# A change to a kernel

A Trainium2 kernel in raw Bass. Each change is traced through the code before it is run; then its result is given, and at the end why.

## The inputs

The reference program's inputs, by name, type and shape:

~~~text
L0_attn_x: float32 [8, 512, 256]
L0_attn_Wq: float32 [256, 1024]
L0_attn_Wk: float32 [256, 256]
L0_attn_Wv: float32 [256, 256]
L0_attn_Wo: float32 [1024, 256]
L0_ffn_Wq: float32 [256, 256]
L0_ffn_bq: float32 [256]
L0_ffn_Wk: float32 [256, 256]
L0_ffn_bk: float32 [256]
L0_ffn_Wv: float32 [256, 256]
L0_ffn_bv: float32 [256]
L0_ffn_Wo: float32 [256, 256]
L0_ffn_bo: float32 [256]
L0_ffn_router_w: float32 [256, 1]
L0_ffn_router_b: float32 [1]
L0_ffn_W1: float32 [4, 256, 1024]
L0_ffn_b1: float32 [4, 1024]
L0_ffn_W2: float32 [4, 1024, 256]
L0_ffn_b2: float32 [4, 256]
L0_ffn_ln1_g: float32 [256]
L0_ffn_ln1_b: float32 [256]
L0_ffn_ln2_g: float32 [256]
L0_ffn_ln2_b: float32 [256]
~~~

## The kernel

This version passes the check below. Parts that the changes do not touch are left out, as marked.

~~~python
from contextlib import ExitStack
import concourse.bass as bass
from concourse import mybir
F32 = mybir.dt.float32
F32R = mybir.dt.float32r
BF16 = mybir.dt.bfloat16
I32 = mybir.dt.int32
ALU = mybir.AluOpType
ACT = mybir.ActivationFunctionType
AX = mybir.AxisListType
P = 128
B = 8
S = 512
D = 256
TT = S // P
KC = D // P
H = 16
EPS = 1e-5
HD = 64
# ... lines 20 to 25 left out
FF = 1024
NE = 4
TOK = 256
TILES = (B * S - NE) // TOK + NE
class Signal:
    def __init__(self, ctx, nc, name, per, credit=0, step=1):
        self.sem = ctx.enter_context(nc.semaphore(name))
        self.per, self.credit, self.step = per, credit, step
    def at(self, b, n):
        return b * (self.per * self.step) + (self.credit + n + 1) * self.step
    def grant(self, eng):
        eng.sem_inc(self.sem, self.credit * self.step)
class LayerNorm:
    def __init__(self, nc, ctx, name, count=TT, turns=1):
        def sb(what, shape):
            return ctx.enter_context(nc.sbuf_tensor(f"{name}_{what}", shape, F32))
        self.nc, self.count = nc, count
        self.stats, self.aggr = sb("stats", [P, count, 6]), sb("aggr", [P, count, 2])
        self.var_eps, self.rstd, self.power = (sb(what, [P, count]) for what in ("var_eps", "rstd", "power"))
        self.stats_done = Signal(ctx, nc, f"{name}_stats_done", count * turns)
        self.aggr_done = Signal(ctx, nc, f"{name}_aggr_done", count * turns)
        self.var_done = Signal(ctx, nc, f"{name}_var_done", turns)
        self.rstd_done = Signal(ctx, nc, f"{name}_rstd_done", turns)
        self.passed = ctx.enter_context(nc.semaphore(f"{name}_passed"))
        self.power_set = ctx.enter_context(nc.semaphore(f"{name}_power_set"))
# ... lines 51 to 57 left out
    def statistics(self, dve, b, src, turn=0):
        for t in range(self.count):
            self.nc.vector.bn_stats(self.stats[:, t, :], src[:, t, :]).then_inc(self.stats_done.sem, 1)
        for t in range(self.count):
            dve.wait_ge(self.stats_done.sem, self.stats_done.at(b, self.count * turn + t))
            dve.sem_inc(self.passed, 1)
# ... lines 64 to 67 left out
    def apply(self, dve, b, src, dst, applied, turn=0):
        dve.wait_ge(self.rstd_done.sem, self.rstd_done.at(b, turn))
        for t in range(self.count):
            self.nc.vector.tensor_scalar(dst[:, t, :], src[:, t, :], self.aggr[:, t, 0:1], self.rstd[:, t:t + 1],
                                         ALU.subtract, ALU.mult).then_inc(applied.sem, 1)
def rotary_attention_phase(nc, x, Wq, Wk, Wv, Wo, rope, slopes, slope_parts, key_rows, ident, place, sorted_z,
# ... lines 74 to 111 left out
    with ExitStack() as ctx:
        def sb(name, shape, dt=F32):
            return ctx.enter_context(nc.sbuf_tensor("a_" + name, shape, dt))
        def ps(name, shape):
            return ctx.enter_context(nc.psum_tensor("a_" + name, shape, F32))
        def sig(name, per, credit=0, step=1):
            return Signal(ctx, nc, "a_" + name, per, credit, step)
# ... lines 119 to 123 left out
        idn = sb("idn", [P, P])
# ... lines 125 to 155 left out
        staged = ctx.enter_context(nc.semaphore("a_staged"))
        loads = ctx.enter_context(nc.semaphore("a_loads"))
        wo_in = ctx.enter_context(nc.semaphore("a_wo_in"))
        slopes_set = ctx.enter_context(nc.semaphore("a_slopes_set"))
        rows_made = ctx.enter_context(nc.semaphore("a_rows_made"))
        alibi_made = ctx.enter_context(nc.semaphore("a_alibi_made"))
        passed = ctx.enter_context(nc.semaphore("a_passed"))
        ones_made = ctx.enter_context(nc.semaphore("a_ones_made"))
# ... lines 164 to 203 left out
        rows = x.rearrange("b (t p) d -> b p t d", p=P)
# ... lines 205 to 209 left out
        block = ctx.enter_context(nc.Block())
        @block.sync
        def _(sp):
            stored.grant(sp)
            sp.dma_start(xn[:, :, :], rows[0]).then_inc(x_in.sem, 16)
            sp.dma_start(idn[:, :], ident).then_inc(staged, 16)
            sp.dma_start(positions, key_rows[1].partition_broadcast(P)).then_inc(staged, 16)
            sp.dma_start(slope_cols, slopes.partition_broadcast(P)).then_inc(staged, 16)
            sp.dma_start(part_cols, slope_parts.partition_broadcast(P)).then_inc(staged, 16)
            sp.dma_start(const_rows, key_rows).then_inc(staged, 16)
            sp.dma_start(wkv[:, :, 0:KV * HD], Wk.rearrange("(c p) n -> p c n", p=P)).then_inc(loads, 16)
            sp.dma_start(wkv[:, :, KV * HD:], Wv.rearrange("(c p) n -> p c n", p=P)).then_inc(loads, 16)
            sp.dma_start(rope_t[:, :, :, :].rearrange("p k t n -> p (k t) n"),
                         rope.rearrange("k (t p) n -> p (k t) n", p=P)).then_inc(loads, 16)
            sp.dma_start(wq[:, :, :], Wq.rearrange("(c p) n -> p c n", p=P)).then_inc(loads, 16)
            heads = Wo.rearrange("(q e a d) n -> e a d q n", e=GRP, a=2, d=HALF)
            for e in range(GRP):
                for a in range(2):
                    sp.dma_start(wo[e * HALF:(e + 1) * HALF, :, a, :], heads[e, a]).then_inc(wo_in, 16)
            def batch(b, more):
                if more:
                    sp.wait_ge(xnT_ps.sem, xnT_ps.at(b, KC - 1))
                    sp.dma_start(xn[:, :, :], rows[b + 1]).then_inc(x_in.sem, 16)
                sp.wait_ge(stored.sem, stored.at(b, -1))
                sp.dma_start(acc[:, :, :], rows[b]).then_inc(res_in.sem, 16)
                sp.wait_ge(acc_done.sem, acc_done.at(b, 1))
                sp.dma_start(out_rows[b], acc[:, :, :]).then_inc(stored.sem, 16)
            passes(sp, batch)
            sp.wait_ge(stored.sem, stored.at(B - 1, 0))
        @block.gpsimd
        def _(pool):
# ... lines 241 to 258 left out
            def gather_fed(b):
                pool.wait_ge(fed_added.sem, fed_added.at(b, -1))
                pool.sem_inc(passed, 1)
                nc.gpsimd.tensor_copy(rows_of[:, :], place[:, bass.ds(b * TT, TT)]).then_inc(rows_known.sem, 1)
                pool.wait_ge(rows_known.sem, rows_known.at(b, 0))
                pool.sem_inc(passed, 1)
# ... lines 265 to 323 left out
        def _(act):
# ... lines 325 to 328 left out
            for g in range(KV):
                nc.scalar.copy(kB[HD:XR, g, :], const_rows).then_inc(rows_made, 1)
            act.wait_ge(rows_made, KV)
            def take_xnT(b):
                for c in range(KC):
                    act.wait_ge(xnT_ps.sem, xnT_ps.at(b, c))
                    nc.scalar.copy(xnT[:, c, :], psR[:, c, :]).then_inc(xnT_sb.sem, 1)
            def high_part(b, n):
                t, i, w = rotated(n)
                if i is None:
                    act.wait_ge(rot_half.sem, rot_half.at(b, n))
                    nc.scalar.copy(v[:, t, :], psS[:, n % 3, KV * HD:]).then_inc(v_done.sem, 1)
                act.wait_ge(rot_sum.sem, rot_sum.at(b, n))
                src = rot[:, n % 2, 0:w].rearrange("p (h d) -> p h d", d=HD)
                if i is None:
                    high = k_tok[:, t, :, 1:3, :]
                    src = src.unsqueeze(2).to_broadcast([P, KV, 2, HD])
                else:
                    high = q_tok[:, t, i * 8:i * 8 + 8, HD:2 * HD]
                nc.scalar.copy(high.bitcast(F32R), src).then_inc(hi_done.sem, 1)
            def take(b, kind, n):
                if kind == "K":
                    act.wait_ge(kT_ps.sem, kT_ps.at(b, 2 * n))
                    nc.scalar.copy(kA[:, n, :], psR[:, bank_of(kind, n), :]).then_inc(kA_done.sem, 1)
                elif kind == "L":
                    act.wait_ge(kT_ps.sem, kT_ps.at(b, 2 * n + 1))
                    nc.scalar.copy(kB[0:HD, n, :], psR[0:HD, bank_of(kind, n), :]).then_inc(kB_done.sem, 1)
                elif kind == "A":
                    act.wait_ge(qAT_ps.sem, qAT_ps.at(b, n))
                    nc.scalar.copy(qA[:, n % RG, :], psR[:, bank_of(kind, n), :]).then_inc(qA_done.sem, 1)
                elif kind == "B":
                    act.wait_ge(qBT_ps.sem, qBT_ps.at(b, n))
                    nc.scalar.copy(qB[:, n % RG, :], psR[0:XR, bank_of(kind, n), :]).then_inc(qB_done.sem, 1)
            def take_output(b, quad):
                act.wait_ge(pv_done.sem, pv_done.at(b, TT * quad + TT - 1))
                nc.scalar.copy(oT[:, quad, :, :], psO[:, :, :]).then_inc(o_taken.sem, 1)
            def take_sums(b, quad):
                act.wait_ge(sums_ps.sem, sums_ps.at(b, quad))
                act.wait_ge(rden_done.sem, rden_done.at(b, quad - 1))
                nc.scalar.copy(den[:, :], psD[:, :]).then_inc(den_taken.sem, 1)
# ... lines 369 to 402 left out
        def _(dve):
# ... lines 404 to 422 left out
            def low_part(b, n):
# ... lines 424 to 426 left out
                if i is None:
                    low, high = k_tok[:, t, :, 0, :], k_tok[:, t, :, 1, :]
                else:
                    hs = slice(i * 8, i * 8 + 8)
                    low, high = q_tok[:, t, hs, 0:HD], q_tok[:, t, hs, HD:2 * HD]
                nc.vector.tensor_tensor(low, src, high, ALU.subtract).then_inc(lo_done.sem, 1)
            def take_max(b, m):
# ... lines 434 to 436 left out
                dve.sem_inc(passed, 1)
# ... lines 438 to 496 left out
        def _(pe):
# ... lines 498 to 511 left out
            def project(b, n):
                t, i, w = rotated(n)
                if n == 0:
                    pe.wait_ge(xnT_sb.sem, xnT_sb.at(b, KC - 1))
# ... lines 516 to 620 left out
            def batch(b, more):
# ... lines 622 to 634 left out
                for part in range(2):
                    weigh(b, QUADS - 1, TT - 1, part)
# ... lines 637 to 640 left out
                    for n in range(2 * QUADS * TT):
                        project_output(b, n)
# ... lines 643 to 649 stand in the diff
    MQ = 2 * MP
    UQ = 8
# ... lines 652 to 654 left out
    with ExitStack() as ctx:
        def sb(name, shape, dt=F32):
            return ctx.enter_context(nc.sbuf_tensor("f_" + name, shape, dt))
        def ps(name, shape):
            return ctx.enter_context(nc.psum_tensor("f_" + name, shape, F32))
        def sig(name, per, credit=0, step=1):
            return Signal(ctx, nc, "f_" + name, per, credit, step)
        wqk = sb("wqk", [P, KC, 2 * D])
        wv = sb("wv", [P, KC, D])
        wo = sb("wo", [P, QUADS, D])
        bqk = sb("bqk", [P, 2 * D])
        bv, bo, g1, b1 = (sb(n, [P, D]) for n in ("bv", "bo", "g1", "b1"))
        idn = sb("idn", [P, P])
# ... lines 668 to 671 left out
        xnT = sb("xnT", [P, KC, S])
# ... lines 673 to 679 left out
        probs = sb("probs", [P, 8, 2, S])
        sums = sb("sums", [P, S])
# ... lines 682 to 687 stand in the diff
        loads = ctx.enter_context(nc.semaphore("f_loads"))
        wo_in = ctx.enter_context(nc.semaphore("f_wo_in"))
        zeroed = ctx.enter_context(nc.semaphore("f_zeroed"))
# ... lines 691 to 696 stand in the diff
        xn_done = sig("xn_done", TT)
        xnb_done = sig("xnb_done", 1, credit=1)
        xnT_ps = sig("xnT_ps", KC, credit=1)
        xnT_sb = sig("xnT_sb", KC)
# ... lines 701 to 725 left out
        rows = x.rearrange("b (t p) d -> b p t d", p=P)
# ... lines 727 to 746 left out
        def passes(engine, batch):
            with engine.Fori(0, B - 1) as b:
                batch(b, True)
            batch(B - 1, False)
        block = ctx.enter_context(nc.Block())
        @block.sync
        def _(sp):
            sp.dma_start(xn[:, :, :], rows[0]).then_inc(x_in.sem, 16)
            sp.dma_start(idn[:, :], ident).then_inc(loads, 16)
            sp.dma_start(wqk[:, :, 0:D], w["Wq"].rearrange("(c p) n -> p c n", p=P)).then_inc(loads, 16)
            sp.dma_start(wqk[:, :, D:], w["Wk"].rearrange("(c p) n -> p c n", p=P)).then_inc(loads, 16)
            sp.dma_start(wv[:, :, :], w["Wv"].rearrange("(c p) n -> p c n", p=P)).then_inc(loads, 16)
            sp.dma_start(bqk[:, 0:D], w["bq"].partition_broadcast(P)).then_inc(loads, 16)
            sp.dma_start(bqk[:, D:], w["bk"].partition_broadcast(P)).then_inc(loads, 16)
            for tile, name in ((bv, "bv"), (bo, "bo"), (g1, "ln1_g"), (b1, "ln1_b")):
                sp.dma_start(tile[:, :], w[name].partition_broadcast(P)).then_inc(loads, 16)
            sp.wait_ge(zeroed, ZEROED)
            heads = w["Wo"].rearrange("(q i d) n -> i d q n", i=4, d=FH)
            for i in range(4):
                sp.dma_start(wo[32 * i:32 * i + FH, :, :], heads[i]).then_inc(wo_in, 16)
            sp.dma_start(sorted_x.rearrange("(n p) d -> p n d", p=P),
# ... lines 768 to 773 stand in the diff
                    sp.sem_inc(passed, 1)
                    sp.wait_ge(xnb_done.sem, xnb_done.at(b, 0))
# ... lines 776 to 781 stand in the diff
            norm_done.grant(pool)
            xnb_done.grant(pool)
# ... lines 784 to 792 left out
            def xnb_sum(b):
                pool.wait_ge(r1_done.sem, r1_done.at(b, -1))
                pool.wait_ge(xn_done.sem, xn_done.at(b, TT - 1))
                bias = bo[:, :].unsqueeze(1).to_broadcast([P, TT, D])
                nc.gpsimd.tensor_tensor(xnb[:, :, :], xn[:, :, :], bias, ALU.add).then_inc(xnb_done.sem, 1)
            def low_parts(b, t):
                pool.wait_ge(hi_done.sem, hi_done.at(b, t))
                src = qk[:, t % 2, :].rearrange("p (a h d) -> p a h d", a=2, d=FH)
                nc.gpsimd.tensor_tensor(q_tok[:, t, :, FH:2 * FH], src[:, 0], q_tok[:, t, :, 0:FH], ALU.subtract)
                nc.gpsimd.tensor_tensor(k_tok[:, t, :, 2 * FH:NEG], src[:, 1], k_tok[:, t, :, 0:FH],
                                        ALU.subtract).then_inc(lo_done.sem, 1)
# ... lines 804 to 807 left out
            def reset_maxima(b):
                pool.wait_ge(qS_ps.sem, qS_ps.at(b, -1))
                pool.sem_inc(passed, 1)
                nc.gpsimd.memset(q_tok[:, :, :, NEG], 0.0).then_inc(neg_reset.sem, 1)
            norm0.raise_variance(pool, 0)
            reset_maxima(0)
            pool.wait_ge(loads, LOADS)
# ... lines 815 to 820 stand in the diff
                if more:
                    norm0.raise_variance(pool, b + 1)
# ... lines 823 to 832 left out
                x1_b = x1[:, bass.ds(b * TT, TT), :]
                gain, offset = (g[:, :].unsqueeze(1).to_broadcast([P, TT, D]) for g in (g1, b1))
                pool.sem_inc(passed, 1)
                nc.gpsimd.tensor_tensor(x1_b, r1[:, :, :], gain, ALU.mult).then_inc(gain_done.sem, 1)
                pool.wait_ge(gain_done.sem, gain_done.at(b, 0))
                pool.sem_inc(passed, 1)
                nc.gpsimd.tensor_tensor(x1_b, x1_b, offset, ALU.add).then_inc(x1_done.sem, 1)
            passes(pool, batch)
        @block.scalar
        def _(act):
# ... lines 843 to 848 left out
            def take_xnT(b):
                for c in range(KC):
                    act.wait_ge(xnT_ps.sem, xnT_ps.at(b, c))
                    nc.scalar.copy(xnT[:, c, :], psR[:, c, :]).then_inc(xnT_sb.sem, 1)
            def high_parts(b, t):
# ... lines 854 to 858 left out
                nc.scalar.copy(k_high.bitcast(F32R),
                               src[:, 1].unsqueeze(2).to_broadcast([P, H, 2, FH])).then_inc(hi_done.sem, 1)
            def take_keys(b, p):
                act.wait_ge(kT_ps.sem, kT_ps.at(b, p))
                nc.scalar.copy(kZ[0:FB, 2 * p % 8, :], psR[0:FB, bank_of("keys", p), :])
                nc.scalar.copy(kZ[FB:, (2 * p + 1) % 8, :], psR[FB:, bank_of("keys", p), :]).then_inc(kZ_done.sem, 1)
            def take_queries(b, p):
                act.wait_ge(qM_ps.sem, qM_ps.at(b, p))
                nc.scalar.copy(qM[:, p % 2, :], psR[:, bank_of("queries", p), :]).then_inc(qM_done.sem, 1)
            def take_shifted(b, p):
                act.wait_ge(qS_ps.sem, qS_ps.at(b, p))
                nc.scalar.copy(qS[:, p % 4, :], psR[:, bank_of("shifted", p), :]).then_inc(qS_done.sem, 1)
            take = {"keys": take_keys, "queries": take_queries, "shifted": take_shifted}
            def take_output(b, quad):
                act.wait_ge(pv_done.sem, pv_done.at(b, 2 * quad + 1))
                nc.scalar.copy(oT[:, quad, :], psO[:, :]).then_inc(o_taken.sem, 1)
# ... lines 875 to 907 left out
        def _(dve):
# ... lines 909 to 928 left out
            def invert_sums(b, quad):
                dve.wait_ge(o_taken.sem, o_taken.at(b, quad))
                dve.wait_ge(norm_done.sem, norm_done.at(b, quad - 1))
                dve.sem_inc(passed, 1)
# ... lines 933 to 975 left out
        def _(pe):
# ... lines 977 to 990 left out
            def project(b, n):
                if n == 0:
                    pe.wait_ge(xnT_sb.sem, xnT_sb.at(b, KC - 1))
# ... lines 994 to 1089 left out
            def batch(b, more):
                for quad in range(QUADS):
                    nxt = quad + 1 < QUADS
                    for u in range(UQ):
# ... lines 1094 to 1102 left out
                        if nxt:
                            scores_for_max(b, (quad + 1) * MQ + 2 * u + 1)
                            for kind, p in extras(quad, u):
                                transposes[kind](b, p)
# ... lines 1107 to 1111 left out
                    for n in range(TT * QUADS):
                        project_output(b, n, False)
            prepare(0)
# ... lines 1115 to 1135 stand in the diff
            return ctx.enter_context(nc.sbuf_tensor("r_" + name, shape, dt))
        ones = sb("ones", [P, P])
        weighed = sb("weighed", [P, 2, D])
# ... lines 1139 to 1145 left out
        expert = sb("expert", [P, CT])
        hot = sb("hot", [P, NE, CT])
        total = sb("total", [P, NE * CT])
        upto = sb("upto", [P, NE * CT])
        ahead = sb("ahead", [P, NE * CT])
        count = sb("count", [P, NE])
        count_i = sb("count_i", [P, NE], I32)
        padded_i = sb("padded_i", [P, NE], I32)
        padded = sb("padded", [P, NE])
        end = sb("end", [P, NE])
        shift = sb("shift", [P, NE])
# ... lines 1157 to 1173 stand in the diff
            nc.gpsimd.memset(shift[:, :], 0.0).then_inc(consts, 1)
            pool.wait_ge(placed, 1)
            for c in range(CT):
                nc.gpsimd.indirect_dma_start(
                    out=sorted_x, out_offset=bass.IndirectOffsetOnAxis(ap=place[:, c:c + 1], axis=0),
                    in_=x1[:, c, :], in_offset=None).then_inc(scattered, 16)
# ... lines 1180 to 1185 stand in the diff
            tokens = hot[:, :, :].rearrange("p e c -> p (e c)")
            nc.tensor.matmul(psP[:, :], tri[:, :], tokens, start=True, stop=True)
            nc.tensor.matmul(psT[:, 0:NE * CT], ones[:, :], tokens, start=True, stop=True).then_inc(sums_ps, 1)
        @block.vector
        def _(dve):
# ... lines 1191 to 1195 left out
            dve.wait_ge(preloaded, 64)
            for c in range(CT):
                if c >= 2:
                    dve.wait_ge(dot_done, c - 1)
                nc.vector.tensor_tensor_reduce(out=weighed[:, c % 2, :], in0=x1[:, c, :], in1=rw[:, :], scale=1.0,
# ... lines 1201 to 1203 left out
            link(nc.vector.tensor_scalar(key[:, :], dots[:, :], rb[:, 0:1], None, ALU.add))
# ... lines 1205 to 1210 left out
            for e in range(NE):
                nc.vector.tensor_scalar(hot[:, e, :], expert[:, :], float(e), None, ALU.is_equal).then_inc(hot_done, 1)
            dve.wait_ge(sums_ps, 1)
            dve.wait_ge(consts, 2)
# ... lines 1215 to 1219 left out
            link(nc.vector.tensor_tensor(count[:, 1:NE], ends[:, 1:NE], ends[:, 0:NE - 1], ALU.subtract))
# ... lines 1221 to 1225 left out
            link(nc.vector.tensor_tensor_scan(end[:, :], ones[:, 0:NE], padded[:, :], 0.0, ALU.mult, ALU.add))
            link(nc.vector.tensor_tensor(shift[:, 1:NE], end[:, 0:NE - 1], ends[:, 0:NE - 1], ALU.subtract))
            flat = row[:, :, :].rearrange("p e c -> p (e c)")
            link(nc.vector.tensor_tensor(flat, psP[:, :], ahead[:, :], ALU.add))
            link(nc.vector.tensor_tensor(row[:, :, :], row[:, :, :],
                                         shift[:, :].unsqueeze(2).to_broadcast([P, NE, CT]), ALU.add))
            link(nc.vector.tensor_tensor(row[:, :, :], row[:, :, :], hot[:, :, :], ALU.mult))
            link(nc.vector.tensor_reduce(row_f[:, :], row[:, :, :].rearrange("p e c -> p c e"), AX.X, ALU.add))
            link(nc.vector.tensor_copy(place[:, :], row_f[:, :]))
            link(nc.vector.tensor_scalar(tile_f[:, 0, :], starts[:, :], end[:, 0:1], None, ALU.is_ge))
            link(nc.vector.scalar_tensor_tensor(tile_f[:, 1, :], starts[:, :], end[:, 1:2], tile_f[:, 0, :],
                                                ALU.is_ge, ALU.add))
# ... lines 1238 to 1261 stand in the diff
        r2 = sb("r2", [P, 2, TC, D])
        z = sb("z", [P, 2, TC, D])
        g2, b2_norm = sb("g2", [P, D]), sb("b2_norm", [P, D])
        norm = LayerNorm(nc, ctx, "e_norm", TC, turns=2)
        psX = ctx.enter_context(nc.psum_tensor("e_psX", [P, 2, 512], F32))
        psH = ctx.enter_context(nc.psum_tensor("e_psH", [P, 4, 512], F32))
        psY = ctx.enter_context(nc.psum_tensor("e_psY", [P, 2, 512], F32))
        passed = ctx.enter_context(nc.semaphore("e_passed"))
        passed_sp = ctx.enter_context(nc.semaphore("e_passed_sp"))
        consts_in = ctx.enter_context(nc.semaphore("e_consts_in"))
# ... lines 1272 to 1286 stand in the diff
        r2_done = sig("r2_done", 2, credit=2)
        normed = sig("normed", 2 * TC)
        gain_done = sig("gain_done", 2, credit=2)
        z_done = sig("z_done", 2)
        stored = [sig(f"stored{k}", 1, credit=1, step=16) for k in range(2)]
        x_tiles = sorted_x.rearrange("(i c p) d -> i p c d", p=P, c=TC)
        z_tiles = sorted_z.rearrange("(i c p) d -> i p c d", p=P, c=TC)
# ... lines 1294 to 1301 stand in the diff
            with engine.Fori(0, LOOPED) as i:
                for k in range(2):
                    step(i, k, 2)
            for t in range(2 * LOOPED, TILES):
                step(t // 2, t % 2, min(2, TILES - 1 - t))
        @block.sync
# ... lines 1308 to 1321 stand in the diff
                    weights.load(sp, 2 * (i + 1) + k, k)
                sp.wait_ge(z_done.sem, z_done.at(i, k))
                sp.dma_start(z_tiles[2 * i + k], z[:, k, :, :]).then_inc(stored[k].sem, 16)
            load_rows(0, 0)
            load_rows(0, 1)
            tiles(sp, step)
            last = divmod(TILES - 1, 2)
            sp.wait_ge(stored[last[1]].sem, stored[last[1]].at(last[0], 0))
            sp.wait_ge(stored[1 - last[1]].sem, stored[1 - last[1]].at((TILES - 2) // 2, 0))
# ... lines 1331 to 1382 stand in the diff
                nc.gpsimd.tensor_tensor(z[:, k, :, :], r2[:, k, :, :], g2[:, :].unsqueeze(1).to_broadcast(wide),
                                        ALU.mult).then_inc(gain_done.sem, 1)
# ... lines 1385 to 1391 stand in the diff
            r2_done.grant(dve)
            h_rest.grant(dve)
            def take_rows(i, k):
                i, place = at_place(i, k)
                dve.wait_ge(xT_ps.sem, xT_ps.at(i, place))
                high, low = (x[:, place, :, :].rearrange("p c n -> p (c n)") for x in (xT_high, xT_low))
# ... lines 1398 to 1409 stand in the diff
                    nc.vector.tensor_tensor(bank(h_low, g), bank(h, g), bank(h_high, g),
# ... lines 1411 to 1417 stand in the diff
                nc.vector.tensor_tensor(r2[:, k, :, :], psY[:, k, :].rearrange("p (c n) -> p c n", c=TC),
                                        xo[:, k, :, :], ALU.add).then_inc(r2_done.sem, 1)
                dve.wait_ge(r2_done.sem, r2_done.at(i, k))
# ... lines 1421 to 1431 stand in the diff
                for c in range(KC):
                    for t in range(TC):
# ... lines 1434 to 1448 stand in the diff
                    parts = [(c, w, x) for c in range(KC)
                             for w, x in ((w1_high, xT_high), (w1_high, xT_low), (w1_low, xT_high))]
                    for n, (c, w, x) in enumerate(parts):
                        last = nc.tensor.matmul(psH[:, m // 2, m % 2 * TOK:(m % 2 + 1) * TOK],
                                                w[:, k, c, m * P:(m + 1) * P], x[:, k, c, :],
                                                start=(n == 0), stop=(n == len(parts) - 1))
                    if m % 2:
# ... lines 1456 to 1462 stand in the diff
                    for n, (m, rows, w) in enumerate(parts):
                        if t == 0 and n < 2 * MC and n % 4 == 0:
                            pe.wait_ge(h_split.sem, h_split.at(i, 4 * k + n // 4))
# ... lines 1466 to 1477 stand in the diff
    inv_freq = 1.0 / np.float32(10000.0) ** (np.arange(0, HD, 2, dtype=np.float32) / np.float32(HD))
    angle = (np.arange(S, dtype=np.float32)[:, None] * inv_freq.astype(np.float32)[None, :]).astype(np.float32)
# ... lines 1480 to 1483 left out
    high = (slopes.view(np.uint32) & np.uint32(0xFFFFF000)).view(np.float32)
    pos = np.arange(S, dtype=np.float32)
    return {
        "rope": np.stack([cos * scale, -sin * scale, sin * scale, cos, -sin, sin]),
        "slopes": slopes,
        "slope_parts": np.stack([high, slopes - high], 1),
# ... lines 1490 to 1492 left out
        "ident": np.eye(P, dtype=np.float32),
# ... lines 1494 to 1498 left out
def block_program(nc, ins, consts, out):
    x = ins["L0_attn_x"]
# ... lines 1501 to 1506 stand in the diff
        with ExitStack() as routed:
            def sb(name, shape):
                return routed.enter_context(nc.sbuf_tensor(name, shape, F32))
            x1 = sb("x1", [P, B * TT, D])
            tri, starts, rw, rb = sb("tri", [P, P]), sb("starts", [P, TILES]), sb("rw", [P, D]), sb("rb", [P, 1])
            preloaded = routed.enter_context(nc.semaphore("preloaded"))
            preloads = [(tri[:, :], consts["before"]),
# ... lines 1514 to 1523 stand in the diff
def kernel(**inputs):
    import numpy as np
# ... lines 1526 to 1529 left out
    def argument(name, a):
        a = np.ascontiguousarray(a)
        arrays[f"in_{name}"] = a
        return nc.dram_tensor(f"in_{name}", a.shape, mybir.dt.from_np(a.dtype), kind="ExternalInput").ap()
    ins = {name: argument(name, inputs[name]) for name in _INS}
    consts = {name: argument(name, a) for name, a in shape_constants().items()}
    out = nc.dram_tensor("out_0", (B, S, D), F32, kind="ExternalOutput").ap()
    block_program(nc, ins, consts, out)
    result = run_bass_kernel_spmd(nc, [arrays], core_ids=[0])
    return np.array(result.results[0]["out_0"])
~~~

## The check

Each version is built for the chip and then run in the instruction-level simulator with its race detector on. The run must end, and the outputs must be finite and agree with the reference within bounds. A version can fail by a data race, a semaphore race, a deadlock, NaN or inf, wrong values, a read of memory that it has not written, or a refusal by the build. The simulator fills memory that was never written with NaN and refuses most reads of bytes that still belong to an earlier tile.

## Change 1, to the kernel above

~~~diff
--- before.py
+++ after.py
@@ -643,7 +643,7 @@
             prepare(0)
             pe.wait_ge(wo_in, WO_LOADS)
             passes(pe, batch)
-def plain_attention_phase(nc, x, w, ident, x1, sorted_x, preloads, preloaded):
+def plain_attention_phase(nc, x, w, ident, x1, sorted_x, preloads, preloaded, w1_parts):
     NB = TT + TT // 2
     QUADS = H // 4
     MP = 2 * TT
@@ -682,6 +682,8 @@
         rsum = sb("rsum", [P, S])
         oT = sb("oT", [P, QUADS, S])
         r1 = sb("r1", [P, TT, D])
+        w1_raw = sb("w1_raw", [P, KC, FF])
+        w1_high, w1_low = sb("w1_high", [P, KC, FF], F32R), sb("w1_low", [P, KC, FF], F32R)
         psS = ps("psS", [P, 4, S])
         psR = ps("psR", [P, RING, S])
         psO = ps("psO", [P, S])
@@ -691,6 +693,10 @@
         cleared = ctx.enter_context(nc.semaphore("f_cleared"))
         passed = ctx.enter_context(nc.semaphore("f_passed"))
         scaled = ctx.enter_context(nc.semaphore("f_scaled"))
+        w1_in = ctx.enter_context(nc.semaphore("f_w1_in"))
+        w1_split = ctx.enter_context(nc.semaphore("f_w1_split"))
+        w1_rest = ctx.enter_context(nc.semaphore("f_w1_rest"))
+        w1_stored = ctx.enter_context(nc.semaphore("f_w1_stored"))
         LOADS = 10 * 16
         ZEROED = 7
         x_in = sig("x_in", 1, step=16)
@@ -768,6 +774,16 @@
                          zeros[:, :].unsqueeze(1).to_broadcast([P, TILES * TOK // P, D])).then_inc(cleared, 16)
             for tile, source in preloads:
                 sp.dma_start(tile, source).then_inc(preloaded, 16)
+            def load_w1(e):
+                sp.dma_start(w1_raw[:, :, :], w["W1"][e].rearrange("(c p) n -> p c n", p=P)).then_inc(w1_in, 16)
+            load_w1(0)
+            for e in range(NE):
+                sp.wait_ge(w1_rest, e + 1)
+                for part, tile in enumerate((w1_high, w1_low)):
+                    sp.dma_start(w1_parts[e, part], tile[:, :, :].rearrange("p c n -> p (c n)").bitcast(F32))\
+                        .then_inc(w1_stored, 16)
+                if e + 1 < NE:
+                    load_w1(e + 1)
             def batch(b, more):
                 if more:
                     sp.wait_ge(xnT_ps.sem, xnT_ps.at(b, KC - 1))
@@ -776,6 +792,7 @@
                     sp.dma_start(xn[:, :, :], rows[b + 1]).then_inc(x_in.sem, 16)
             passes(sp, batch)
             sp.wait_ge(cleared, 16)
+            sp.wait_ge(w1_stored, 2 * NE * 16)
         @block.gpsimd
         def _(pool):
             lo_done.grant(pool)
@@ -815,6 +832,14 @@
             xnb_sum(0)
             for t in range(TT):
                 low_parts(0, t)
+            for e in range(NE):
+                pool.wait_ge(w1_in, 16 * (e + 1))
+                if e > 0:
+                    pool.wait_ge(w1_stored, 2 * 16 * e)
+                nc.gpsimd.tensor_copy(w1_high[:, :, :], w1_raw[:, :, :]).then_inc(w1_split, 1)
+                pool.wait_ge(w1_split, e + 1)
+                nc.gpsimd.tensor_tensor(w1_low[:, :, :], w1_raw[:, :, :], w1_high[:, :, :],
+                                        ALU.subtract).then_inc(w1_rest, 1)
             def batch(b, more):
                 for quad in range(1, QUADS):
                     normalize(b, quad - 1)
@@ -1115,21 +1140,23 @@
             pe.wait_ge(wo_in, 4 * 16)
             passes(pe, batch)
 class ExpertWeights:
-    def __init__(self, nc, ctx, W1, b1, W2, b2, tile_expert):
-        def sb(name, shape):
-            return ctx.enter_context(nc.sbuf_tensor("w_" + name, shape, F32))
-        self.nc, self.sources, self.tile_expert = nc, (W1, b1, W2, b2), tile_expert
-        self.w1, self.w2 = sb("w1", [P, 2, KC, FF]), sb("w2", [P, 2, FF // P, D])
-        self.o1_rows, self.o2 = sb("o1_rows", [FF // P, 2, P]), sb("o2", [P, 2, D])
-        self.w_in = [Signal(ctx, nc, f"w_in{k}", 1, step=64) for k in range(2)]
+    def __init__(self, nc, ctx, w1_parts, tile_expert):
+        def sb(name, shape, dt=F32):
+            return ctx.enter_context(nc.sbuf_tensor("w_" + name, shape, dt))
+        self.nc, self.w1_parts, self.tile_expert = nc, w1_parts, tile_expert
+        self.w1_high, self.w1_low = (sb(n, [P, 2, KC, FF], F32R) for n in ("w1_high", "w1_low"))
+        self.w2_high, self.w2_low = (sb(n, [P, NE, FF // P * D], F32R) for n in ("w2_high", "w2_low"))
+        self.o1, self.o2 = sb("o1", [P, NE * FF // P]), sb("o2", [P, NE, D])
+        self.idn = sb("idn", [P, P])
+        self.w_in = [Signal(ctx, nc, f"w_in{k}", 1, step=32) for k in range(2)]
+    def expert(self, engine, tile):
+        return engine.value_load(self.tile_expert[0:1, bass.ds(tile, 1)], min_val=0, max_val=NE - 1)
     def load(self, sp, tile, k):
-        W1, b1, W2, b2 = self.sources
-        e = sp.value_load(self.tile_expert[0:1, bass.ds(tile, 1)], min_val=0, max_val=NE - 1)
-        sp.dma_start(self.w1[:, k, :, :], W1[e].rearrange("(c p) n -> p c n", p=P)).then_inc(self.w_in[k].sem, 16)
-        sp.dma_start(self.w2[:, k, :, :], W2[e].rearrange("(m p) n -> p m n", p=P)).then_inc(self.w_in[k].sem, 16)
-        sp.dma_start(self.o1_rows[:, k, :], b1[e].rearrange("(m p) -> m p", p=P)).then_inc(self.w_in[k].sem, 16)
-        sp.dma_start(self.o2[:, k, :], b2[e].partition_broadcast(P)).then_inc(self.w_in[k].sem, 16)
-def routing_phase(nc, x1, tri, starts, rw, rb, preloaded, place, tile_expert, sorted_x, weights):
+        e = self.expert(sp, tile)
+        for part, high_or_low in enumerate((self.w1_high, self.w1_low)):
+            sp.dma_start(high_or_low[:, k, :, :].rearrange("p c n -> p (c n)").bitcast(F32),
+                         self.w1_parts[e, part]).then_inc(self.w_in[k].sem, 16)
+def routing_phase(nc, x1, tri, starts, rw, rb, preloaded, place, tile_expert, sorted_x, weights, W2, b1, b2, ident):
     CT = B * TT
     with ExitStack() as ctx:
         def sb(name, shape, dt=F32):
@@ -1157,17 +1184,44 @@
         row = sb("row", [P, NE, CT])
         row_f = sb("row_f", [P, CT])
         tile_f = sb("tile_f", [P, 2, TILES])
+        o1_rows = sb("o1_rows", [NE * FF // P, P])
+        w2 = sb("w2", [P, 2, FF // P * D])
         psP = ctx.enter_context(nc.psum_tensor("r_psP", [P, NE * CT], F32))
         psT = ctx.enter_context(nc.psum_tensor("r_psT", [P, 512], F32))
+        psB = ctx.enter_context(nc.psum_tensor("r_psB", [P, 512], F32))
         consts, dot_done, hot_done, sums_ps, chain, placed, scattered = (
             ctx.enter_context(nc.semaphore("r_" + n)) for n in
             ("consts", "dot_done", "hot_done", "sums_ps", "chain", "placed", "scattered"))
+        o1_in, o2_in, o1_ps, o1_sb, w2_split, w2_rest = (
+            ctx.enter_context(nc.semaphore("r_" + n)) for n in
+            ("o1_in", "o2_in", "o1_ps", "o1_sb", "w2_split", "w2_rest"))
+        w2_in = [ctx.enter_context(nc.semaphore(f"r_w2_in{k}")) for k in range(2)]
         block = ctx.enter_context(nc.Block())
         @block.sync
         def _(sp):
+            def load_w2(e):
+                sp.dma_start(w2[:, e % 2, :].rearrange("p (m n) -> p m n", n=D),
+                             W2[e].rearrange("(m p) n -> p m n", p=P)).then_inc(w2_in[e % 2], 16)
+            sp.dma_start(weights.idn[:, :], ident).then_inc(o1_in, 16)
+            sp.dma_start(o1_rows[:, :], b1.rearrange("e (m p) -> (e m) p", p=P)).then_inc(o1_in, 16)
+            for e in range(2):
+                load_w2(e)
+            sp.dma_start(weights.o2[:, :, :], b2.partition_broadcast(P)).then_inc(o2_in, 16)
             sp.wait_ge(placed, 1)
             for k in range(2):
                 weights.load(sp, k, k)
+            for e in range(2, NE):
+                sp.wait_ge(w2_rest, e - 1)
+                load_w2(e)
+            sp.wait_ge(o2_in, 16)
+        @block.scalar
+        def _(act):
+            for e in range(NE):
+                act.wait_ge(w2_in[e % 2], 16 * (e // 2 + 1))
+                nc.scalar.copy(weights.w2_high[:, e, :], w2[:, e % 2, :]).then_inc(w2_split, 1)
+                if e == 0:
+                    act.wait_ge(o1_ps, 1)
+                    nc.scalar.copy(weights.o1[:, :], psB[:, 0:NE * FF // P]).then_inc(o1_sb, 1)
         @block.gpsimd
         def _(pool):
             nc.gpsimd.memset(ones[:, :], 1.0).then_inc(consts, 1)
@@ -1180,6 +1234,9 @@
             pool.wait_ge(scattered, 16 * CT)
         @block.tensor
         def _(pe):
+            pe.wait_ge(o1_in, 32)
+            rows = NE * FF // P
+            nc.tensor.transpose(psB[:, 0:rows], o1_rows[:, :], weights.idn[0:rows, 0:rows]).then_inc(o1_ps, 1)
             pe.wait_ge(preloaded, 64)
             pe.wait_ge(consts, 2)
             pe.wait_ge(hot_done, NE)
@@ -1238,24 +1295,24 @@
             link(nc.vector.scalar_tensor_tensor(tile_f[:, 0, :], starts[:, :], end[:, 2:3], tile_f[:, 1, :],
                                                 ALU.is_ge, ALU.add))
             nc.vector.tensor_copy(tile_expert[:, :], tile_f[:, 0, :]).then_inc(placed, 1)
-def experts_phase(nc, weights, gain, offset, ident, sorted_x, sorted_z):
+            for e in range(NE):
+                dve.wait_ge(w2_split, e + 1)
+                nc.vector.tensor_tensor(weights.w2_low[:, e, :], w2[:, e % 2, :], weights.w2_high[:, e, :],
+                                        ALU.subtract).then_inc(w2_rest, 1)
+def experts_phase(nc, weights, gain, offset, sorted_x, sorted_z):
     MC = FF // P
     TC = TOK // P
     NG = MC // 2
-    NW = KC * FF // 512
     LOOPED = (TILES - 3) // 2
     with ExitStack() as ctx:
         def sb(name, shape, dt=F32):
             return ctx.enter_context(nc.sbuf_tensor("e_" + name, shape, dt))
         def sig(name, per, credit=0, step=1):
             return Signal(ctx, nc, "e_" + name, per, credit, step)
-        w1, w2, o1_rows, o2, w_in = weights.w1, weights.w2, weights.o1_rows, weights.o2, weights.w_in
-        idn = sb("idn", [P, P])
-        o1 = sb("o1", [P, 2, MC])
+        o1, o2, w_in, idn = weights.o1, weights.o2, weights.w_in, weights.idn
+        w1_high, w1_low, w2_high, w2_low = weights.w1_high, weights.w1_low, weights.w2_high, weights.w2_low
         xs = sb("xs", [P, 2, TC, D])
         h = sb("h", [P, MC, TOK])
-        w1_high, w1_low = (sb(n, [P, 2, KC, FF], F32R) for n in ("w1_high", "w1_low"))
-        w2_high, w2_low = (sb(n, [P, 2, MC, D], F32R) for n in ("w2_high", "w2_low"))
         xT_high, xT_low = (sb(n, [P, 2, KC, TOK], F32R) for n in ("xT_high", "xT_low"))
         h_high, h_low = (sb(n, [P, MC, TOK], F32R) for n in ("h_high", "h_low"))
         xo = sb("xo", [P, 2, TC, D])
@@ -1272,15 +1329,10 @@
         x_in = [sig(f"x_in{k}", 1, step=16) for k in range(2)]
         xT_ps = sig("xT_ps", 2)
         xT_sb = sig("xT_sb", 2)
-        o1_ps = sig("o1_ps", 2)
-        o1_sb = sig("o1_sb", 2)
         h_ps = sig("h_ps", MC)
         h_sb = sig("h_sb", MC, credit=4)
         h_split = sig("h_split", MC)
         h_rest = sig("h_rest", MC, credit=4)
-        w_split = sig("w_split", 4 * NW)
-        w1_rest = sig("w1_rest", 2 * NW)
-        w2_rest = sig("w2_rest", 2 * NW)
         xT_split = sig("xT_split", 2)
         y_ps = sig("y_ps", 2)
         xo_done = sig("xo_done", 2)
@@ -1294,8 +1346,6 @@
         block = ctx.enter_context(nc.Block())
         def at_place(i, k):
             return (i, k) if k < 2 else (i + 1, 0)
-        def chunk(weights, place, q):
-            return weights[:, place, :, :].rearrange("p a n -> p (a n)")[:, q * 512:(q + 1) * 512]
         def bank(tile, g):
             return tile[:, 2 * g:2 * g + 2, :].rearrange("p a n -> p (a n)")
         def tiles(engine, step):
@@ -1308,14 +1358,13 @@
         def _(sp):
             for s in stored:
                 s.grant(sp)
-            sp.dma_start(idn[:, :], ident).then_inc(consts_in, 16)
             sp.dma_start(g2[:, :], gain.partition_broadcast(P)).then_inc(consts_in, 16)
             sp.dma_start(b2_norm[:, :], offset.partition_broadcast(P)).then_inc(consts_in, 16)
             def load_rows(i, k):
                 sp.dma_start(xs[:, k, :, :], x_tiles[2 * i + k]).then_inc(x_in[k].sem, 16)
             def step(i, k, follow):
                 if follow == 2:
-                    for done, n in ((h_ps, NG * k), (w2_rest, NW * k + NW - 1), (xo_done, k)):
+                    for done, n in ((h_ps, NG * k + NG - 1), (xo_done, k)):
                         sp.wait_ge(done.sem, done.at(i, n))
                         sp.sem_inc(passed_sp, 1)
                     load_rows(i + 1, k)
@@ -1331,52 +1380,34 @@
         @block.scalar
         def _(act):
             h_sb.grant(act)
-            def split_weights(i, k):
-                i, place = at_place(i, k)
-                act.wait_ge(w_in[place].sem, w_in[place].at(i, 0))
-                for high, whole in ((w1_high, w1), (w2_high, w2)):
-                    for q in range(NW):
-                        nc.scalar.copy(chunk(high, place, q), chunk(whole, place, q)).then_inc(w_split.sem, 1)
             def step(i, k, follow):
-                act.wait_ge(o1_ps.sem, o1_ps.at(i, k))
-                nc.scalar.copy(o1[:, k, :], psY[:, k, 0:MC]).then_inc(o1_sb.sem, 1)
-                act.wait_ge(o1_sb.sem, o1_sb.at(i, k))
+                e = weights.expert(act, 2 * i + k)
                 for g in range(NG):
                     n = NG * k + g
                     act.wait_ge(h_ps.sem, h_ps.at(i, n))
                     act.wait_ge(h_rest.sem, h_rest.at(i, n - NG))
                     for m in (2 * g, 2 * g + 1):
                         last = nc.scalar.activation(h[:, m, :], psH[:, g, m % 2 * TOK:(m % 2 + 1) * TOK],
-                                                    ACT.Relu, bias=o1[:, k, m:m + 1])
+                                                    ACT.Relu, bias=o1[:, bass.ds(e * MC + m, 1)])
                     last.then_inc(h_sb.sem, 1)
                     act.wait_ge(h_sb.sem, h_sb.at(i, n))
                     nc.scalar.copy(bank(h_high, g), bank(h, g)).then_inc(h_split.sem, 1)
-                if follow:
-                    split_weights(i, k + 1)
-            split_weights(0, 0)
             tiles(act, step)
         @block.gpsimd
         def _(pool):
             gain_done.grant(pool)
             norm.set_power(pool)
-            pool.wait_ge(consts_in, 48)
+            pool.wait_ge(consts_in, 32)
             wide = [P, TC, D]
             def residual(i, k):
+                e = weights.expert(pool, 2 * i + k)
                 pool.wait_ge(x_in[k].sem, x_in[k].at(i, 0))
-                pool.wait_ge(w_in[k].sem, w_in[k].at(i, 0))
                 pool.wait_ge(r2_done.sem, r2_done.at(i, k - 2))
-                nc.gpsimd.tensor_tensor(xo[:, k, :, :], xs[:, k, :, :], o2[:, k, :].unsqueeze(1).to_broadcast(wide),
+                nc.gpsimd.tensor_tensor(xo[:, k, :, :], xs[:, k, :, :],
+                                        o2[:, bass.ds(e, 1), :].to_broadcast(wide),
                                         ALU.add).then_inc(xo_done.sem, 1)
-            def split_rest(i, k):
-                i, place = at_place(i, k)
-                for q in range(NW):
-                    pool.wait_ge(w_split.sem, w_split.at(i, 2 * NW * place + NW + q))
-                    nc.gpsimd.tensor_tensor(chunk(w2_low, place, q), chunk(w2, place, q), chunk(w2_high, place, q),
-                                            ALU.subtract).then_inc(w2_rest.sem, 1)
             def step(i, k, follow):
                 residual(i, k)
-                if follow:
-                    split_rest(i, k + 1)
                 norm.raise_variance(pool, i, k)
                 pool.wait_ge(normed.sem, normed.at(i, TC * k + TC - 1))
                 pool.wait_ge(stored[k].sem, stored[k].at(i, -1))
@@ -1385,7 +1416,6 @@
                 pool.wait_ge(gain_done.sem, gain_done.at(i, k))
                 nc.gpsimd.tensor_tensor(z[:, k, :, :], z[:, k, :, :], b2_norm[:, :].unsqueeze(1).to_broadcast(wide),
                                         ALU.add).then_inc(z_done.sem, 1)
-            split_rest(0, 0)
             tiles(pool, step)
         @block.vector
         def _(dve):
@@ -1398,12 +1428,6 @@
                 nc.vector.tensor_copy(high, psX[:, place, :]).then_inc(xT_split.sem, 1)
                 dve.wait_ge(xT_split.sem, xT_split.at(i, place))
                 nc.vector.tensor_tensor(low, psX[:, place, :], high, ALU.subtract).then_inc(xT_sb.sem, 1)
-            def split_rest(i, k):
-                i, place = at_place(i, k)
-                for q in range(NW):
-                    dve.wait_ge(w_split.sem, w_split.at(i, 2 * NW * place + q))
-                    nc.vector.tensor_tensor(chunk(w1_low, place, q), chunk(w1, place, q), chunk(w1_high, place, q),
-                                            ALU.subtract).then_inc(w1_rest.sem, 1)
             def step(i, k, follow):
                 for g in range(NG):
                     dve.wait_ge(h_split.sem, h_split.at(i, NG * k + g))
@@ -1411,7 +1435,6 @@
                                             ALU.subtract).then_inc(h_rest.sem, 1)
                 if follow:
                     take_rows(i, k + 1)
-                    split_rest(i, k + 1)
                 dve.wait_ge(y_ps.sem, y_ps.at(i, k))
                 dve.wait_ge(xo_done.sem, xo_done.at(i, k))
                 dve.wait_ge(gain_done.sem, gain_done.at(i, k - 2))
@@ -1421,11 +1444,9 @@
                 norm.statistics(dve, i, r2[:, k, :, :], k)
                 norm.apply(dve, i, r2[:, k, :, :], r2[:, k, :, :], normed, k)
             take_rows(0, 0)
-            split_rest(0, 0)
             tiles(dve, step)
         @block.tensor
         def _(pe):
-            pe.wait_ge(consts_in, 48)
             def transpose_tile(i, k):
                 i, place = at_place(i, k)
                 pe.wait_ge(x_in[place].sem, x_in[place].at(i, 0))
@@ -1434,15 +1455,10 @@
                         last = nc.tensor.transpose(psX[:, place, c * TOK + t * P:c * TOK + (t + 1) * P],
                                                    xs[:, place, t, c * P:(c + 1) * P], idn[:, :])
                 last.then_inc(xT_ps.sem, 1)
-            def transpose_offsets(i, k):
-                i, place = at_place(i, k)
-                pe.wait_ge(w_in[place].sem, w_in[place].at(i, 0))
-                pe.wait_ge(r2_done.sem, r2_done.at(i, place - 2))
-                pe.sem_inc(passed, 1)
-                nc.tensor.transpose(psY[:, place, 0:MC], o1_rows[:, place, :], idn[0:MC, 0:MC]).then_inc(o1_ps.sem, 1)
             def step(i, k, follow):
+                e = weights.expert(pe, 2 * i + k)
                 pe.wait_ge(xT_sb.sem, xT_sb.at(i, k))
-                pe.wait_ge(w1_rest.sem, w1_rest.at(i, NW * k + NW - 1))
+                pe.wait_ge(w_in[k].sem, w_in[k].at(i, 0))
                 for m in range(MC):
                     if m % 2 == 0:
                         pe.wait_ge(h_sb.sem, h_sb.at(i, 4 * k + m // 2 - 4))
@@ -1456,7 +1472,7 @@
                         last.then_inc(h_ps.sem, 1)
                 if follow:
                     transpose_tile(i, k + 1)
-                pe.wait_ge(w2_rest.sem, w2_rest.at(i, NW * k + NW - 1))
+                pe.wait_ge(r2_done.sem, r2_done.at(i, k - 2))
                 parts = [(m, h_high, w) for m in range(MC) for w in (w2_high, w2_low)]
                 parts += [(m, h_low, w2_high) for m in range(MC)]
                 for t in range(TC):
@@ -1466,12 +1482,10 @@
                         if t == 0 and n == 2 * MC:
                             pe.wait_ge(h_rest.sem, h_rest.at(i, 4 * k + 3))
                         last = nc.tensor.matmul(psY[:, k, t * D:(t + 1) * D], rows[:, m, t * P:(t + 1) * P],
-                                                w[:, k, m, :], start=(n == 0), stop=(n == len(parts) - 1))
+                                                w[:, bass.ds(e, 1), m * D:(m + 1) * D]
+                                                .rearrange("p e n -> p (e n)"), start=(n == 0), stop=(n == len(parts) - 1))
                 last.then_inc(y_ps.sem, 1)
-                if follow:
-                    transpose_offsets(i, k + 1)
             transpose_tile(0, 0)
-            transpose_offsets(0, 0)
             tiles(pe, step)
 def shape_constants():
     import numpy as np
@@ -1501,6 +1515,7 @@
     w = {n[len("L0_ffn_"):]: ap for n, ap in ins.items() if n.startswith("L0_ffn_")}
     sorted_x = nc.dram_tensor("sorted_x", (TILES * TOK, D), F32, kind="Internal").ap()
     sorted_z = nc.dram_tensor("sorted_z", (TILES * TOK, D), F32, kind="Internal").ap()
+    w1_parts = nc.dram_tensor("w1_parts", (NE, 2, P, KC * FF), F32, kind="Internal").ap()
     with ExitStack() as ctx:
         place = ctx.enter_context(nc.sbuf_tensor("place", [P, B * TT], I32))
         tile_expert = ctx.enter_context(nc.sbuf_tensor("tile_expert", [P, TILES], I32))
@@ -1514,10 +1529,11 @@
                         (starts[:, :], consts["tile_starts"].partition_broadcast(P)),
                         (rw[:, :], w["router_w"].rearrange("d a -> (d a)").partition_broadcast(P)),
                         (rb[:, :], w["router_b"].partition_broadcast(P))]
-            plain_attention_phase(nc, x, w, consts["ident"], x1, sorted_x, preloads, preloaded)
-            weights = ExpertWeights(nc, routed, w["W1"], w["b1"], w["W2"], w["b2"], tile_expert)
-            routing_phase(nc, x1, tri, starts, rw, rb, preloaded, place, tile_expert, sorted_x, weights)
-            experts_phase(nc, weights, w["ln2_g"], w["ln2_b"], consts["ident"], sorted_x, sorted_z)
+            plain_attention_phase(nc, x, w, consts["ident"], x1, sorted_x, preloads, preloaded, w1_parts)
+            weights = ExpertWeights(nc, routed, w1_parts, tile_expert)
+            routing_phase(nc, x1, tri, starts, rw, rb, preloaded, place, tile_expert, sorted_x, weights,
+                          w["W2"], w["b1"], w["b2"], consts["ident"])
+            experts_phase(nc, weights, w["ln2_g"], w["ln2_b"], sorted_x, sorted_z)
         rotary_attention_phase(nc, x, *(ins["L0_attn_" + n] for n in ("Wq", "Wk", "Wv", "Wo")), consts["rope"],
                                consts["slopes"], consts["slope_parts"], consts["key_rows"], consts["ident"],
                                place, sorted_z, out)
~~~

### Trace

1. The diff, hunk by hunk.
- The plain attention phase takes `w1_parts`.
- It gains w1_raw, w1_high and w1_low (8 KiB per partition each) and semaphores w1_in, w1_split, w1_rest, w1_stored.
- SP gains a prologue loop that loads W1[e] and stores both parts to DRAM, plus a final wait of 2*NE*16 = 128. Pool gains the splitting loop.
- ExpertWeights now holds w1 parts (2 slots), w2 parts for all four experts, o1, o2 and idn. w_in steps by 32.
- Routing gains o1_rows, w2 (2 slots), psB, eight semaphores, an ACT program, a PE transpose and a DVE subtract loop.
- Experts loses its own idn, the w_split/w1_rest/w2_rest/o1 signals, `chunk`, `split_weights`, `split_rest` and `transpose_offsets`. SP waits for all h_ps groups of a tile. ACT, Pool and PE read the expert with value_load. consts_in falls to 32. psY is guarded by r2_done in PE.
- `block_program` adds the DRAM tensor and changes the calls.

2. Prologue ring. For e=0, `load_w1(0)` brings w1_in to 16. Pool waits 16, copies to w1_high (w1_split 1), waits 1, subtracts into w1_low (w1_rest 1). SP waits w1_rest 1, issues two stores, then load 1. Does load 1 overwrite w1_raw under a reader? The copy finished before w1_split 1 and the subtract before w1_rest 1, so no. For e=1 Pool waits w1_in 32 and `w1_stored, 2 * 16 * e` = 32. At that point only the two e=0 stores can have incremented, because the e=1 stores need w1_rest 2. The count is therefore full for both. For e=3 the wait is 96 and the end value 128. Closed.

3. Can SP and Pool block each other there? Pool reaches the loop after `low_parts(0, t)`, which needs hi_done, hence xn, weights and the projection. SP issued those DMAs earlier, and its wait on `zeroed` stands before the new code. Of what batch 0 waits for, only xn for b=1 comes from SP's `batch`. The other engines may stall while Pool splits, but w1_in comes from SP alone and w1_rest from Pool alone. No cycle appears in the printed lines.

4. Space. Attention grows by 24 KiB. Printed tiles include x1 32, probs 32, oT 8 and wqk 4 KiB, but kZ, q_tok, k_tok and others are declared in left-out lines, so no total can be formed. Experts: weights are w1 16+16, w2 32+32, o2 4, idn 0.5, o1 0.125, about 100.6 KiB. x1 adds 32, and xs 4, h 8, xT 8, h parts 16, xo, r2, z 12, g2 and b2_norm 2: about 183 KiB with small items, against roughly 208. Routing adds 16 KiB for w2 over a much smaller set. PSUM in routing takes three banks at most.

5. F32R and DMA. A HWDGE DMA may not cast. Both stores and both loads use `.bitcast(F32)`, with F32 in DRAM, so bytes move unchanged. The values stored were written through F32R outputs by Pool, an engine that already wrote F32R w2_low. Their view `p c n -> p (c n)` is [128, 2048] on both sides, and W1 is laid out `(c p) n -> p c n` as before. Is w1_parts written before it is read? SP waits 128 before the block ends, and the load is in the next block. Closed.

6. Routing. ACT e=0 waits w2_in[0] 16; e=1 w2_in[1] 16; e=2 w2_in[0] 32; e=3 w2_in[1] 32. SP issues e=2 after `w2_rest, 1`, so the DVE subtract of e=0 is done, and that subtract had waited w2_split 1, so the ACT copy is done too. e=3 waits 2. SP stands first on `placed`; DVE increments it before its w2 loop, so that wait closes no cycle. ACT e=0 also waits o1_ps, and the PE transpose is PE's first work, after o1_in 32. Both DMAs of o1_in are awaited in full.

7. Offsets. o1_rows is [32, 128], identity [0:32, 0:32], output psB[:, 0:32]. Column e*8+m holds b1[e] chunk m, and ACT reads `e * MC + m`. o2 is [P, 4, 256], loaded and awaited by `o2_in, 16`. o1 is written by ACT with o1_sb awaited by nobody; the reader is ACT in a later block, after three more ACT copies that DVE awaits. ScalarE is strict FIFO by the Trainium skill's PSUM page, though FIFO issue alone would not settle visibility. The intervening waited copies and the block end separate the two accesses.

8. w1 slots in experts. SP waits `h_ps, NG * k + NG - 1`: 8i+4k+4, so i=0,k=0 gives 4 and i=7,k=1 gives 64. That is the last increment of the tile's first-layer matmuls, and the Trainium skill's TensorE page states that matmuls complete in program order. So reloading w1 slot k meets no reader. xs[k] was transposed earlier on PE, and xo_done covers Pool's read. PE waits `w_in[k].at(i, 0)`: 32 for i=0, 288 for tile 18 (i=8). SP loads 18 in step t=16, where follow = min(2, 2) = 2. Closed.

9. Removed `transpose_offsets` carried the psY guard. The new wait `r2_done.at(i, k - 2)` is 2i+k+1 with a grant of 2: tile 0 needs 1, tile 2 needs 3, hence tile 0's addition. psY[:, k] has no ACT reader now. Removed `consts_in, 48` in PE covered idn; idn is now awaited by o1_in in the routing block. Pool's 32 equals the two remaining DMAs. h_high is rewritten only after h_ps of the next tile, behind the second-layer matmuls in PE order.

10. Dynamic operands. `w[:, bass.ds(e, 1), m * D:(m + 1) * D]` gives [P, 256] at e*2048+m*256, matching the `(m p) n -> p m n` layout. The Pool operand broadcasts [P,1,256] to [P,2,256]. Is a register-held ACTIVATE bias, or four engines using value_load, accepted? The Trainium skill does not say; nothing printed refuses it. tile_expert is written before the block.

11. No fault was found. The riskiest new access is the w1 slot reload under the PE, closed by the h_ps wait on the last group. The remaining doubts are the unprinted attention space total and the dynamic bias operand. The forecast is a pass.

Verdict before the run: it passes the check (chance of passing: 77 in 100).

### Result

The version passed the check. It also gave the right result on a Trainium2 chip.

## Why change 1 passed

A near version failed with a semaphore race:

~~~text
SemaphoreRace: Activation (I-2813) waits for semaphore $164 r_w2_in >= 16, which can be met by SP (I-2763) (incremented it to 16) and also by SP (I-2764) (incremented it to 32): on hardware the wait may pass after either.
~~~

From that version to this one:

~~~diff
--- before.py
+++ after.py
@@ -1193,7 +1193,8 @@
             ctx.enter_context(nc.semaphore("r_" + n)) for n in
             ("consts", "dot_done", "hot_done", "sums_ps", "chain", "placed", "scattered"))
-        o1_in, o2_in, w2_in, o1_ps, o1_sb, w2_split, w2_rest = (
+        o1_in, o2_in, o1_ps, o1_sb, w2_split, w2_rest = (
             ctx.enter_context(nc.semaphore("r_" + n)) for n in
-            ("o1_in", "o2_in", "w2_in", "o1_ps", "o1_sb", "w2_split", "w2_rest"))
+            ("o1_in", "o2_in", "o1_ps", "o1_sb", "w2_split", "w2_rest"))
+        w2_in = [ctx.enter_context(nc.semaphore(f"r_w2_in{k}")) for k in range(2)]
         block = ctx.enter_context(nc.Block())
         @block.sync
@@ -1201,5 +1202,5 @@
             def load_w2(e):
                 sp.dma_start(w2[:, e % 2, :].rearrange("p (m n) -> p m n", n=D),
-                             W2[e].rearrange("(m p) n -> p m n", p=P)).then_inc(w2_in, 16)
+                             W2[e].rearrange("(m p) n -> p m n", p=P)).then_inc(w2_in[e % 2], 16)
             sp.dma_start(weights.idn[:, :], ident).then_inc(o1_in, 16)
             sp.dma_start(o1_rows[:, :], b1.rearrange("e (m p) -> (e m) p", p=P)).then_inc(o1_in, 16)
@@ -1217,5 +1218,5 @@
         def _(act):
             for e in range(NE):
-                act.wait_ge(w2_in, 16 * (e + 1))
+                act.wait_ge(w2_in[e % 2], 16 * (e // 2 + 1))
                 nc.scalar.copy(weights.w2_high[:, e, :], w2[:, e % 2, :]).then_inc(w2_split, 1)
                 if e == 0:
~~~

The easiest place to break is the two-slot W2 ring in routing. `for e in range(2): load_w2(e)` issues two DMAs with no wait between them. ACT must then know that slot 0 has landed before it copies `w2[:, e % 2, :]`.

The line that keeps this right is `then_inc(w2_in[e % 2], 16)`, paired with `act.wait_ge(w2_in[e % 2], 16 * (e // 2 + 1))`. Each semaphore then has one load in flight:
- Experts 0 and 1 wait for 16 on different semaphores.
- Experts 2 and 3 wait for 32.
- Load 2 is issued only after `sp.wait_ge(w2_rest, e - 1)`, here 1. That increment follows the DVE subtract of expert 0, which waited for the ACT copy, which waited for 16 on `w2_in[0]`. Load 3 waits for `w2_rest` 2 in the same way.

The near version used one `w2_in`. Its message says that ACT's wait for >= 16 could be met by SP I-2763 or SP I-2764, likely the loads of experts 0 and 1.

The message gives the checker's rule. The Trainium skill's DMA page gives the reason: engines finish independently, so two DMAs in flight on one semaphore can fill the count early. That page asks for one semaphore per in-flight slot. A stale W2 read by the near version on a chip is not run.

The trace in hindsight. One number in step 8 is false: tile 18 has i=9 and k=0, by `step(t // 2, t % 2, ...)`, so PE waits for 320 on `w_in[0]`, the count of its ten loads. The 288 at i=8 belongs to tile 16. The conclusion of that step stands. Step 6 decided it: its values 16, 16, 32, 32 and the `w2_rest` waits 1 and 2 recount correctly. It did not state that loads 0 and 1 are in flight together, so it left the purpose of the two semaphores implicit. Step 2 applied that rule to `w1_stored`, where 32, 96 and the final 128 also recount.

Step 4 left the attention space total open because tiles are unprinted, and step 10 left the dynamic bias operand and `value_load` open. The accepted build and the right result on the chip settle these for this kernel. Step 7 leaned on the block end for the unwaited `o1_sb`, and step 3 on printed lines only; the run found no fault in either.

To carry over. When a change prefetches into several slots by DMA, check that no two loads in flight increment the semaphore on which a consumer waits for only the first, and that each reload waits for a chain that includes the previous wait on that slot's semaphore, or the increments which that wait counted.
